# A change to a kernel

A Trainium2 kernel in raw Bass. Each change is traced through the code before it is run; then its result is given, and at the end why.

## The inputs

From the reference program:

~~~python
kernel_name = 'mk_adj_resnorm_d4_adj_r2_c87d3d'
~~~

The reference program's inputs, by name, type and shape:

~~~text
x: float32 [128, 64, 384]
adj: float32 [128, 64, 64]
L0_gnn_Wq: float32 [384, 384]
L0_gnn_Wk: float32 [384, 384]
L0_gnn_Wv: float32 [384, 384]
L0_gnn_bv: float32 [384]
L0_gnn_Wo: float32 [384, 384]
L0_gnn_bo: float32 [384]
L1_gnn_Wq: float32 [384, 384]
L1_gnn_bq: float32 [384]
L1_gnn_Wk: float32 [384, 384]
L1_gnn_bk: float32 [384]
L1_gnn_Wv: float32 [384, 384]
L1_gnn_bv: float32 [384]
L1_gnn_beta: float32 []
L2_gnn_Wl: float32 [2, 384, 384]
L2_gnn_bl: float32 [2, 384]
L2_gnn_Ws: float32 [2, 384, 384]
L2_gnn_bs: float32 [2, 384]
L2_gnn_Wr: float32 [2, 384, 384]
L2_gnn_br: float32 [2, 384]
L2_gnn_ln_w: float32 [2, 384]
L2_gnn_ln_b: float32 [2, 384]
L3_gnn_Wq: float32 [384, 384]
L3_gnn_Wk: float32 [384, 384]
L3_gnn_Wv: float32 [384, 384]
L3_gnn_bv: float32 [384]
L3_gnn_Wo: float32 [384, 384]
L3_gnn_bo: float32 [384]
~~~

## The kernel

This version passes the check below. Parts that the changes do not touch are left out, as marked.

~~~python
from contextlib import ExitStack
import concourse.bass as bass
from concourse import mybir
F32 = mybir.dt.float32
F32R = mybir.dt.float32r
ALU = mybir.AluOpType
ACT = mybir.ActivationFunctionType
AX = mybir.AxisListType
P = 128
NODES = 64
D = 384
KT = D // P
HEADS = 12
PAIRS = HEADS // 2
GPU = P // NODES
UNITS = 4
ROWS = P * UNITS
LN_EPS = 1e-5
LN_EPS_INNER = 1e-12
MASKED = -9000000000000000.0
SPLIT = ((0, 0), (1, 0), (0, 1))
def counted(value):
    return not isinstance(value, int) or value > 0
def inside(index, count):
    return not isinstance(index, int) or 0 <= index < count
def over_groups(eng, groups, group):
    pairs = groups // 2
    for par in range(2):
        group(par, 0, par)
    with eng.Fori(1, pairs - 1) as pair:
        for par in range(2):
            group(pair * 2 + par, pair, par)
    for par in range(2):
        group(groups - 2 + par, pairs - 1, par)
class Shared:
    def __init__(self, nc, ctx, first_mats):
        def sb(name, shape, dt=F32):
            return ctx.enter_context(nc.sbuf_tensor(name, shape, dt))
        self.ones = sb("ones", [P, P])
        self.ident = sb("ident", [P, P])
        self.pick = sb("pick", [P, P], F32R)
        self.mhalf = sb("mhalf", [P, 1])
        self.epst = sb("epst", [P, 1])
        self.epsi = sb("epsi", [P, 1])
        self.v2 = [sb(f"v2{b}", [P, UNITS * GPU, PAIRS, 64]) for b in range(2)]
        self.k4 = [sb(f"k4{b}", [P, GPU, KT, 4, NODES]) for b in range(2)]
        self.raw = [sb(f"raw{m}", [P, KT, D]) for m in range(4)]
        self.s_raw = [nc.alloc_semaphore(f"s_raw{m}") for m in range(4)]
        self.loads = [0] * 4
        c_const = nc.alloc_semaphore("c_const")
        c_zero = nc.alloc_semaphore("c_zero")
        c_pick = nc.alloc_semaphore("c_pick")
        with nc.Block() as block:
            @block.sync
            def _(sp):
                self.load(sp, first_mats)
            @block.gpsimd
            def _(pool):
                nc.gpsimd.memset(self.ones[:, :], 1.0).then_inc(c_const, 1)
                nc.gpsimd.memset(self.mhalf[:, :], -0.5).then_inc(c_const, 1)
                nc.gpsimd.memset(self.epst[:, :], LN_EPS).then_inc(c_const, 1)
                nc.gpsimd.memset(self.epsi[:, :], LN_EPS_INNER).then_inc(c_const, 1)
                pool.wait_ge(c_const, 4)
                nc.gpsimd.affine_select(out=self.ident[:, :], in_=self.ones[:, :], compare_op=ALU.is_equal, fill=0.0,
                                        base=0, pattern=[[-1, P]], channel_multiplier=1).then_inc(c_const, 1)
                for b in range(2):
                    nc.gpsimd.memset(self.k4[b][:, :, :, :, :], 0.0).then_inc(c_zero, 1)
            @block.vector
            def _(dve):
                nc.vector.memset(self.pick[:, :].bitcast(F32), 0.0).then_inc(c_pick, 1)
                dve.wait_ge(c_pick, 1)
                dve.wait_ge(c_const, 4)
                for row in (0, 32):
                    nc.vector.tensor_copy(self.pick[row:row + 1, :], self.ones[row:row + 1, :]).then_inc(c_const, 1)
                for b in range(2):
                    nc.vector.memset(self.v2[b][:, :, :, :], 0.0).then_inc(c_zero, 1)
    def load(self, sp, mats, free=None):
        for m, mat in enumerate(mats):
# ... lines 79 to 82 left out
class Pass:
    def __init__(self, nc, ctx, tag):
        self.nc, self.ctx, self.tag, self.sems = nc, ctx, tag, []
    def sb(self, name, shape, dt=F32):
        return self.ctx.enter_context(self.nc.sbuf_tensor(f"{self.tag}_{name}", shape, dt))
    def ps(self, name, shape):
        return self.ctx.enter_context(self.nc.psum_tensor(f"{self.tag}_{name}", shape, F32))
    def sem(self, name):
        self.sems.append(self.nc.alloc_semaphore(f"{self.tag}_{name}"))
        return self.sems[-1]
def attention_pass(nc, tag, src, dst, adj, weights, scale, transposed, wo, bv, bo, beta, edge_factor, groups,
                   shared, next_mats):
    units = groups * UNITS
    mats, row_bias_cols = weights
    NM = len(mats)
# ... lines 98 to 100 left out
    dst_u = dst.rearrange("(i u p) d -> i u p d", u=UNITS, p=P)
    with ExitStack() as ctx:
        a = Pass(nc, ctx, tag)
        W = [a.sb(f"w{m}", [P, 2, KT, D], F32R) for m in range(NM)]
        ident, raw, s_raw = shared.ident, shared.raw, shared.s_raw
        mhalf, epst = shared.mhalf, shared.epst
        loaded = [16 * n for n in shared.loads]
        bvs = a.sb("bvs", [P, PAIRS, 64])
        bos = a.sb("bos", [P, D])
        qkb = a.sb("qkb", [P, 2, KT])
        betas = a.sb("betas", [P, 1])
        xa = a.sb("xa", [P, UNITS, D])
        xT = [a.sb(f"xT{b}", [P, 2, KT, ROWS], F32R) for b in range(2)]
        edge = [a.sb(f"edge{b}", [P, UNITS, NODES]) for b in range(2)]
        off = a.sb("off", [P, UNITS, NODES])
        sbias = [a.sb(f"sbias{b}", [P, UNITS, NODES]) for b in range(2)]
        qT = [a.sb(f"qT{b}", [P, KT, ROWS]) for b in range(2)]
        kT = [a.sb(f"kT{b}", [P, KT, ROWS]) for b in range(2)]
        v2, k4 = shared.v2, shared.k4
        sc = [a.sb(f"sc{b}", [P, HEADS, NODES]) for b in range(2)]
        pr = [a.sb(f"pr{b}", [P, HEADS, NODES]) for b in range(2)]
        st = [a.sb(f"st{b}", [P, 6, HEADS]) for b in range(2)]
        pT = [a.sb(f"pT{b}", [P, PAIRS, P]) for b in range(2)]
        oT = [a.sb(f"oT{b}", [P, 2, KT, P], F32R if wo else F32) for b in range(2)]
        xr = [a.sb(f"xr{b}", [P, D]) for b in range(2)]
        res = [a.sb(f"res{b}", [P, D]) for b in range(2)]
        ln = [a.sb(f"ln{b}", [P, 10]) for b in range(2)]
        yo = [a.sb(f"yo{b}", [P, D]) for b in range(2)]
        ps_s = a.ps("ps_s", [P, 2 * 512])
        ps_t = a.ps("ps_t", [P, 2 * 512])
        ps_o = a.ps("ps_o", [P, 512])
        ps_y = a.ps("ps_y", [P, 512])
        ps_p = [a.ps(f"ps_p{b}", [P, 512]) for b in range(2)]
        ps_w = [*ps_p, ps_o, ps_y]
        s_small = a.sem("s_small")
        c_zero = a.sem("c_zero")
        pe_w, act_w, dve_w = a.sem("pe_w"), a.sem("act_w"), a.sem("dve_w")
        s_xa = a.sem("s_xa")
        s_edge = [a.sem(f"s_edge{b}") for b in range(2)]
        s_xr = [a.sem(f"s_xr{b}") for b in range(2)]
        s_out = [a.sem(f"s_out{b}") for b in range(2)]
        pe_x, pe_p, pe_s, pe_t, pe_o, pe_y = (a.sem(x) for x in ("pe_x", "pe_p", "pe_s", "pe_t", "pe_o", "pe_y"))
        act_x, act_qk, act_v, act_e, act_pT, act_o = (
            a.sem(x) for x in ("act_x", "act_qk", "act_v", "act_e", "act_pT", "act_o"))
        dve_x, dve_off, dve_bias, dve_k4, dve_sc, dve_mx, dve_mn, dve_sum, dve_inv, dve_o = (
            a.sem(x) for x in ("dve_x", "dve_off", "dve_bias", "dve_k4", "dve_sc", "dve_mx", "dve_mn",
                               "dve_sum", "dve_inv", "dve_o"))
        dve_m0, dve_rinv, dve_res, dve_bn, dve_mv, dve_y = (
            a.sem(x) for x in ("dve_m0", "dve_rinv", "dve_res", "dve_bn", "dve_mv", "dve_y"))
        pool_sub, pool_p, pool_ve, pool_rs, pool_v, pool_xr = (
            a.sem(x) for x in ("pool_sub", "pool_p", "pool_ve", "pool_rs", "pool_v", "pool_xr"))
        n_small = 2 + (bo is not None) + (2 if row_bias_cols else 0) + (beta is not None)
        steps = NM * KT
        AHEAD = (("q", 0), ("x", 0), ("q", 1), ("q", 2), ("x", 1), ("k", 0), ("k", 1), ("k", 2), ("x", 2),
                 ("v", 0), ("v", 1), ("v", 2), ("v", 3))
        BETWEEN = (((), (0,), (1, 2)), ((), (3,), (4, 5)), ((6,), (7,), (8, 9)), ((10,), (11,), (12,)))
        def exists(i, pos):
            return inside(i + (2 if AHEAD[pos][0] == "x" else 1), groups)
        def bank_of(par, pos):
            return ps_p[(par + pos) % 2]
# ... lines 161 to 169 left out
        def _(sp):
            sp.dma_start(xa[:, :, :], src_g[0]).then_inc(s_xa, 16)
            sp.wait_ge(c_zero, 1)
            for odd in range(2):
                heads = bv.rearrange("(a h o d) -> a h o d", a=1, o=2, d=32)[:, :, odd, :]
                sp.dma_start(bvs[64 * odd:64 * odd + 64, :, 32 * odd:32 * odd + 32],
                             heads.to_broadcast([64, PAIRS, 32])).then_inc(s_small, 16)
            if bo is not None:
                sp.dma_start(bos[:, :], bo.rearrange("(a d) -> a d", a=1).to_broadcast([P, D])).then_inc(s_small, 16)
            for j, b in enumerate(row_bias_cols or ()):
                sp.dma_start(qkb[:, j, :], b.rearrange("(t p) -> p t", p=P),
                             allow_slow_non_contiguous=True).then_inc(s_small, 16)
            if beta is not None:
                sp.dma_start(betas[:, :], beta.to_broadcast([P, 1])).then_inc(s_small, 16)
            sp.dma_start(edge[0][:, :, :], adj_g[0]).then_inc(s_edge[0], 16)
            sp.wait_ge(pe_x, KT)
            sp.dma_start(xa[:, :, :], src_g[1]).then_inc(s_xa, 16)
            shared.load(sp, next_mats, lambda m: sp.wait_ge(dve_w, KT * min(m + 1, NM)))
            def store(n, i, s):
                if inside(n, units):
                    sp.wait_ge(dve_y, n + 1)
                    sp.dma_start(dst_u[i, s], yo[s % 2][:, :]).then_inc(s_out[s % 2], 16)
            def group(i, pair, par):
                for s in range(UNITS):
                    n = i * UNITS + s
                    if s == 0 and inside(i + 1, groups):
                        if counted((i - 1) * UNITS + UNITS):
                            sp.wait_ge(dve_sc, (i - 1) * UNITS + UNITS)
                        sp.dma_start(edge[1 - par][:, :, :], adj_g[i + 1]).then_inc(s_edge[1 - par], 16)
                    if s == 0 and inside(i + 2, groups):
                        sp.wait_ge(pe_x, KT * (i + 2))
                        sp.dma_start(xa[:, :, :], src_g[i + 2]).then_inc(s_xa, 16)
                    if counted(n - 1):
                        sp.wait_ge(dve_res, n - 1)
                    sp.dma_start(xr[s % 2][:, :], src_u[i, s]).then_inc(s_xr[s % 2], 16)
                    if s >= 2:
                        store(n - 2, i, s - 2)
                    else:
                        store(n - 2, i - 1, s + 2)
            over_groups(sp, groups, group)
            store(units - 2, groups - 1, 2)
            store(units - 1, groups - 1, 3)
            for b in range(2):
                sp.wait_ge(s_out[b], 16 * (units // 2))
        @block.gpsimd
        def _(pool):
            def rstd(n, b):
                if inside(n, units):
                    pool.wait_ge(dve_mv, n + 1)
                    nc.gpsimd.tensor_tensor(ln[b][:, 8:9], ln[b][:, 7:8], epst[:, :], ALU.add).then_inc(pool_ve, 1)
                    pool.wait_ge(pool_ve, n + 1)
                    nc.gpsimd.tensor_tensor(ln[b][:, 9:10], ln[b][:, 8:9], mhalf[:, :], ALU.pow).then_inc(pool_rs, 1)
            def value_bias(n, par, s):
                pool.wait_ge(act_v, n + 1)
                got = v2[par][:, GPU * s:GPU * s + GPU, :, :]
                nc.gpsimd.tensor_tensor(got, got, bvs[:, :, :].unsqueeze(1).to_broadcast([P, GPU, PAIRS, 64]),
                                        ALU.add).then_inc(pool_v, 1)
            def output_bias(n, count, b):
                if not inside(n, units) or bo is None:
                    return
                pool.wait_ge(s_xr[b], 16 * (count + 1))
                nc.gpsimd.tensor_tensor(xr[b][:, :], xr[b][:, :], bos[:, :], ALU.add).then_inc(pool_xr, 1)
            pool.wait_ge(s_small, 16 * n_small)
            def group(i, pair, par):
                for s in range(UNITS):
                    n, b = i * UNITS + s, s % 2
                    rstd(n - 2, b)
                    pool.wait_ge(dve_mx, n + 1)
                    if counted(2 * (n - 1)):
                        pool.wait_ge(pe_t, 2 * (n - 1))
                    nc.gpsimd.tensor_tensor(pr[b][:, :, :], sc[b][:, :, :],
                                            st[b][:, 0, :].unsqueeze(2).to_broadcast([P, HEADS, NODES]),
                                            ALU.subtract).then_inc(pool_sub, 1)
                    value_bias(n, par, s)
                    output_bias(n - 1, pair * 4 + 2 * par + (s - 1) // 2, (s - 1) % 2)
                    pool.wait_ge(dve_rinv, n + 1)
                    nc.gpsimd.tensor_tensor(pr[b][:, :, :], pr[b][:, :, :],
                                            st[b][:, 5, :].unsqueeze(2).to_broadcast([P, HEADS, NODES]),
                                            ALU.mult).then_inc(pool_p, 1)
            over_groups(pool, groups, group)
            output_bias(units - 1, units // 2 - 1, 1)
            rstd(units - 2, 0)
            rstd(units - 1, 1)
        @block.tensor
        def _(pe):
            if transposed:
                for m in range(NM):
                    pe.wait_ge(s_raw[m], loaded[m])
                    for t in range(KT):
# ... lines 259 to 261 left out
                        for o in range(KT):
                            last = nc.tensor.transpose(ps_w[step % 4][:, o * P:(o + 1) * P],
                                                       raw[m][:, o, t * P:(t + 1) * P], ident[:, :])
                        last.then_inc(pe_w, 1)
            def rows_T(g, t, bank):
                for u in range(UNITS):
                    last = nc.tensor.transpose(bank[:, u * P:(u + 1) * P], xa[:, u, t * P:(t + 1) * P], ident[:, :])
                last.then_inc(pe_x, 1)
            def ahead(i, par, pos):
                if not exists(i, pos):
# ... lines 272 to 274 left out
                if kind == "x":
                    if counted(KT * (at + 2) + o + 1):
                        pe.wait_ge(dve_x, KT * (at + 2) + o + 1)
                elif kind == "v":
                    if counted(UNITS * (at + 1) + o + 1):
                        pe.wait_ge(act_v, UNITS * (at + 1) + o + 1)
                else:
                    if counted(6 * (at + 1) + (3 if kind == "k" else 0) + o + 1):
                        pe.wait_ge(act_qk, 6 * (at + 1) + (3 if kind == "k" else 0) + o + 1)
                kind, o = AHEAD[pos]
                if kind == "x":
# ... lines 286 to 288 left out
                pe.wait_ge(act_x, KT * (i + 2))
                pe.wait_ge(dve_x, KT * (i + 2))
                rows = xT[1 - par]
                if kind == "v":
                    for c, (l, r) in enumerate(SPLIT):
                        for t in range(KT):
                            last = nc.tensor.matmul(bank[:, :D], rows[:, l, t, o * P:(o + 1) * P], W[2][:, r, t, :],
                                                    start=c + t == 0, stop=c == 2 and t == KT - 1)
                else:
                    m = "qk".index(kind)
                    for c, (l, r) in enumerate(SPLIT):
                        for t in range(KT):
                            last = nc.tensor.matmul(bank[:, :], W[m][:, l, t, o * P:(o + 1) * P], rows[:, r, t, :],
                                                    start=c + t == 0, stop=c == 2 and t == KT - 1)
                last.then_inc(pe_p, 1)
            def scores(n, par, s):
                if not inside(n, units):
                    return
                pe.wait_ge(dve_k4, n + 1)
                if counted(n):
                    pe.wait_ge(dve_sc, n)
                for t in range(KT):
                    for g in range(GPU):
                        c = s * P + g * NODES
                        last = nc.tensor.matmul(ps_s[g * NODES:(g + 1) * NODES, t * 256:(t + 1) * 256],
                                                qT[par][:, t, c:c + NODES], k4[s % 2][:, g, t, :, :],
                                                start=True, stop=True)
                last.then_inc(pe_s, 1)
            def probs_T(n, b):
                if not inside(n, units):
                    return
                pe.wait_ge(pool_p, n + 1)
                for h in range(PAIRS):
                    if h in (0, 4):
                        if counted(2 * n - 1 + (h == 4)):
                            pe.wait_ge(act_pT, 2 * n - 1 + (h == 4))
                    last = nc.tensor.transpose(ps_t[:, h * P:(h + 1) * P], pr[b][:, 2 * h:2 * h + 2, :], ident[:, :])
                    if h in (3, 5):
                        last.then_inc(pe_t, 1)
            def values(n, par, s):
                if not inside(n, units):
                    return
                pe.wait_ge(act_pT, 2 * (n + 1))
                pe.wait_ge(pool_v, n + 1)
                if counted(n):
                    pe.wait_ge(act_o, n)
                if wo:
                    if counted(n):
                        pe.wait_ge(dve_o, n)
                for h in range(PAIRS):
                    for g in range(GPU):
                        r = 64 * (h % 2)
                        last = nc.tensor.matmul(ps_o[r:r + 64, (h // 2) * P + g * NODES:(h // 2) * P + (g + 1) * NODES],
                                                v2[par][:, GPU * s + g, h, :], pT[s % 2][:, h, g * NODES:(g + 1) * NODES],
                                                start=True, stop=True)
                last.then_inc(pe_o, 1)
            def output(n, b):
                if not inside(n, units):
                    return
                pe.wait_ge(act_o, n + 1)
                if counted(n):
                    pe.wait_ge(dve_res, n)
                if wo:
                    pe.wait_ge(dve_o, n + 1)
                    for c, (l, r) in enumerate(SPLIT):
                        for t in range(KT):
                            last = nc.tensor.matmul(ps_y[:, :D], oT[b][:, l, t, :], W[3][:, r, t, :],
                                                    start=c + t == 0, stop=c == 2 and t == KT - 1)
                else:
                    for t in range(KT):
                        last = nc.tensor.transpose(ps_y[:, t * P:(t + 1) * P], oT[b][:, 0, t, :], ident[:, :])
                last.then_inc(pe_y, 1)
            pe.wait_ge(s_xa, 16)
            pe.wait_ge(dve_w, steps)
            for t in range(KT):
                if t == 2:
                    pe.wait_ge(dve_x, 1)
                rows_T(0, t, bank_of(1, t - 3))
            for pos in range(len(AHEAD)):
                ahead(-1, 1, pos)
            def fill(i, par, s, c):
                for pos in BETWEEN[s][c]:
                    ahead(i, par, pos)
            def group(i, pair, par):
                for s in range(UNITS):
                    n = i * UNITS + s
                    ppar, ps = (par, s - 1) if s else (1 - par, UNITS - 1)
                    scores(n, par, s)
                    fill(i, par, s, 0)
                    probs_T(n - 1, ps % 2)
                    fill(i, par, s, 1)
                    values(n - 1, ppar, ps)
                    fill(i, par, s, 2)
                    output(n - 1, ps % 2)
            over_groups(pe, groups, group)
            probs_T(units - 1, 1)
            values(units - 1, 1, UNITS - 1)
            output(units - 1, 1)
        @block.scalar
        def _(act):
            for step in range(steps):
                m, t = divmod(step, KT)
                if transposed:
                    act.wait_ge(pe_w, step + 1)
                    nc.scalar.activation(W[m][:, 0, t, :], ps_w[step % 4][:, :D], ACT.Copy).then_inc(act_w, 1)
                else:
                    act.wait_ge(s_raw[m], loaded[m])
                    nc.scalar.activation(W[m][:, 0, t, :], raw[m][:, t, :], ACT.Copy).then_inc(act_w, 1)
            if row_bias_cols:
                act.wait_ge(s_small, 16 * n_small)
            def rows_T(g, gpar, t, bank):
                act.wait_ge(pe_x, KT * g + t + 1)
                nc.scalar.activation(xT[gpar][:, 0, t, :], bank[:, :], ACT.Copy).then_inc(act_x, 1)
            def taken(g, gpar, idx, bank):
                act.wait_ge(pe_p, 10 * g + idx + 1)
                if idx < 6:
                    m, o = divmod(idx, 3)
                    if inside(g - 2, groups):
                        if counted(UNITS * (g - 1)):
                            act.wait_ge(pe_s, UNITS * (g - 1))
                        if counted(UNITS * (g - 1)):
                            act.wait_ge(dve_k4, UNITS * (g - 1))
                    out = (qT, kT)[m][gpar][:, o, :]
                    if row_bias_cols:
                        i = nc.scalar.activation(out, bank[:, :], ACT.Identity, bias=qkb[:, m, o:o + 1])
                    else:
                        i = nc.scalar.activation(out, bank[:, :], ACT.Copy)
                    i.then_inc(act_qk, 1)
                else:
                    u = idx - 6
                    if counted(UNITS * (g - 2) + u + 1):
                        act.wait_ge(pe_o, UNITS * (g - 2) + u + 1)
                    for g2 in range(GPU):
                        for odd in range(2):
                            got = bank[g2 * NODES:(g2 + 1) * NODES, :D].rearrange("p (h o d) -> p h o d", o=2, d=32)
                            i = nc.scalar.activation(v2[gpar][64 * odd:64 * odd + 64, GPU * u + g2, :, 32 * odd:32 * odd + 32],
# ... lines 425 to 433 left out
            def fill(i, par, s, c):
                for pos in BETWEEN[s][c]:
                    ahead(i, par, pos)
# ... lines 437 to 440 left out
            def probs_T(n, b):
                if not inside(n, units):
                    return
                for half, (lo, hi) in enumerate(((0, 4), (4, 6))):
                    act.wait_ge(pe_t, 2 * n + half + 1)
                    if counted(n - 1):
                        act.wait_ge(pe_o, n - 1)
                    nc.scalar.activation(pT[b][:, lo:hi, :], ps_t[:, lo * P:hi * P].rearrange("p (h q) -> p h q", q=P),
                                         ACT.Copy).then_inc(act_pT, 1)
            def exp(n, b):
                act.wait_ge(pool_sub, n + 1)
                nc.scalar.activation(pr[b][:, :, :], pr[b][:, :, :], ACT.Exp).then_inc(act_e, 1)
            def values(n, b):
                if not inside(n, units):
                    return
                act.wait_ge(pe_o, n + 1)
                if counted(n - 1):
                    act.wait_ge(pe_y, n - 1)
                if wo:
                    if counted(n - 1):
                        act.wait_ge(dve_o, n - 1)
                nc.scalar.activation(oT[b][:, 0, :, :], ps_o[:, :D].rearrange("p (t q) -> p t q", q=P),
                                     ACT.Copy).then_inc(act_o, 1)
            def group(i, pair, par):
                for s in range(UNITS):
# ... lines 466 to 485 left out
        def _(dve):
            nc.vector.memset(bvs[:, :, :], 0.0).then_inc(c_zero, 1)
            for step in range(steps):
                m, t = divmod(step, KT)
                dve.wait_ge(act_w, step + 1)
                got = ps_w[step % 4][:, :D] if transposed else raw[m][:, t, :]
                nc.vector.tensor_tensor(W[m][:, 1, t, :], got, W[m][:, 0, t, :].bitcast(F32),
                                        ALU.subtract).then_inc(dve_w, 1)
            def rows_T(g, gpar, t, bank):
                dve.wait_ge(act_x, KT * g + t + 1)
                nc.vector.tensor_tensor(xT[gpar][:, 1, t, :], bank[:, :], xT[gpar][:, 0, t, :].bitcast(F32),
                                        ALU.subtract).then_inc(dve_x, 1)
            def fill(i, par, s):
                for chunk in BETWEEN[s]:
                    for pos in chunk:
                        kind, t = AHEAD[pos]
                        if kind == "x" and exists(i, pos):
                            rows_T(i + 2, par, t, bank_of(par, pos))
            def edges(g, pair, gpar):
                if not inside(g, groups):
                    return
                dve.wait_ge(s_edge[gpar], 16 * (pair + 1))
                if beta is not None:
                    dve.wait_ge(dve_bias, g)
                    nc.vector.tensor_scalar(off[:, :, :], edge[gpar][:, :, :], 0.0, MASKED, ALU.is_le, ALU.mult).then_inc(dve_off, 1)
                    dve.wait_ge(dve_off, g + 1)
                    nc.vector.scalar_tensor_tensor(out=sbias[gpar][:, :, :], in0=edge[gpar][:, :, :], scalar=betas[:, 0:1],
                                                   in1=off[:, :, :], op0=ALU.mult, op1=ALU.add).then_inc(dve_bias, 1)
                else:
                    nc.vector.tensor_scalar(sbias[gpar][:, :, :], edge[gpar][:, :, :], edge_factor, 0.0, ALU.mult, ALU.add).then_inc(dve_bias, 1)
            def spread(n, i, par, s):
                if not inside(n, units):
                    return
                dve.wait_ge(act_qk, 6 * (i + 1))
                if counted(n - 1):
                    dve.wait_ge(pe_s, n - 1)
                for j in range(4):
                    q = slice(32 * j, 32 * j + 32)
                    got = kT[par][q, :, s * P:(s + 1) * P].rearrange("p t (g k) -> p g t k", g=GPU)
                    last = nc.vector.tensor_copy(k4[s % 2][q, :, :, j, :], got)
                last.then_inc(dve_k4, 1)
            def softmax_max(n, par, s):
                b = s % 2
                dve.wait_ge(pe_s, n + 1)
                dve.wait_ge(dve_bias, ni[0] + 1)
                if counted(n - 1):
                    dve.wait_ge(pool_sub, n - 1)
                nc.vector.scalar_tensor_tensor(
                    out=sc[b][:, :, :], in0=ps_s[:, :HEADS * NODES].rearrange("p (h k) -> p h k", k=NODES), scalar=scale,
                    in1=sbias[par][:, s, :].unsqueeze(1).to_broadcast([P, HEADS, NODES]), op0=ALU.mult, op1=ALU.add,
                ).then_inc(dve_sc, 1)
                dve.wait_ge(dve_sc, n + 1)
                if counted(n - 1):
                    dve.wait_ge(pool_p, n - 1)
                nc.vector.tensor_reduce(st[b][:, 0, :], sc[b][:, :, :], AX.X, ALU.max).then_inc(dve_mx, 1)
                if wo:
                    nc.vector.tensor_reduce(st[b][:, 1, :], sc[b][:, :, :], AX.X, ALU.min).then_inc(dve_mn, 1)
            def softmax_sum(n, s):
                b = s % 2
                dve.wait_ge(act_e, n + 1)
                nc.vector.tensor_reduce(st[b][:, 2, :], pr[b][:, :, :], AX.X, ALU.add).then_inc(dve_sum, 1)
                if wo:
                    dve.wait_ge(dve_mn, n + 1)
                    dve.wait_ge(dve_mx, n + 1)
                    nc.vector.scalar_tensor_tensor(out=st[b][:, 3, :], in0=st[b][:, 1, :], scalar=-1.0, in1=st[b][:, 0, :],
                                                   op0=ALU.mult, op1=ALU.max).then_inc(dve_m0, 1)
                    dve.wait_ge(dve_sum, n + 1)
                    nc.vector.reciprocal(st[b][:, 4, :], st[b][:, 2, :]).then_inc(dve_inv, 1)
                    dve.wait_ge(dve_inv, n + 1)
                    dve.wait_ge(dve_m0, n + 1)
                    nc.vector.scalar_tensor_tensor(out=st[b][:, 5, :], in0=st[b][:, 3, :], scalar=0.0, in1=st[b][:, 4, :],
                                                   op0=ALU.not_equal, op1=ALU.mult).then_inc(dve_rinv, 1)
                else:
                    dve.wait_ge(dve_sum, n + 1)
                    nc.vector.reciprocal(st[b][:, 5, :], st[b][:, 2, :]).then_inc(dve_rinv, 1)
            def low_part(n, b):
                if not inside(n, units) or not wo:
                    return
                dve.wait_ge(act_o, n + 1)
                nc.vector.tensor_tensor(oT[b][:, 1, :, :], ps_o[:, :D].rearrange("p (t q) -> p t q", q=P),
                                        oT[b][:, 0, :, :].bitcast(F32), ALU.subtract).then_inc(dve_o, 1)
            def residual(n, count, b):
                if not inside(n, units):
                    return
                dve.wait_ge(pe_y, n + 1)
                if bo is None:
                    dve.wait_ge(s_xr[b], 16 * (count + 1))
                else:
                    dve.wait_ge(pool_xr, n + 1)
                nc.vector.tensor_tensor(res[b][:, :], ps_y[:, :D], xr[b][:, :], ALU.add).then_inc(dve_res, 1)
                dve.wait_ge(dve_res, n + 1)
                nc.vector.bn_stats(ln[b][:, 0:6], res[b][:, :]).then_inc(dve_bn, 1)
                dve.wait_ge(s_small, 16)
                dve.wait_ge(dve_bn, n + 1)
                nc.vector.bn_aggr(ln[b][:, 6:8], ln[b][:, 0:6]).then_inc(dve_mv, 1)
            def normed(n, count, b):
                if not inside(n, units):
                    return
                dve.wait_ge(pool_rs, n + 1)
                dve.wait_ge(dve_mv, n + 1)
                if counted(16 * count):
                    dve.wait_ge(s_out[b], 16 * count)
                nc.vector.tensor_scalar(yo[b][:, :], res[b][:, :], ln[b][:, 6:7], ln[b][:, 9:10], ALU.subtract,
                                        ALU.mult).then_inc(dve_y, 1)
            if row_bias_cols or beta is not None:
                dve.wait_ge(s_small, 16 * n_small)
            for t in range(KT):
                rows_T(0, 0, t, bank_of(1, t - 3))
            edges(0, 0, 0)
            fill(-1, 1, 0)
            fill(-1, 1, 1)
            fill(-1, 1, 2)
            spread(0, 0, 0, 0)
            fill(-1, 1, 3)
            ni = [0]
            def group(i, pair, par):
                ni[0] = i
                for s in range(UNITS):
                    n = i * UNITS + s
                    count = pair * 4 + 2 * par + s // 2 - 1
                    residual(n - 2, count, s % 2)
                    softmax_max(n, par, s)
                    normed(n - 2, count, s % 2)
                    if s < UNITS - 1:
                        spread(n + 1, i, par, s + 1)
                    else:
                        spread(n + 1, i + 1, 1 - par, 0)
                    if s == 2:
                        edges(i + 1, pair + (1 if par else 0), 1 - par)
                    low_part(n - 1, (s - 1) % 2)
                    softmax_sum(n, s)
                    fill(i, par, s)
            over_groups(dve, groups, group)
            low_part(units - 1, 1)
            for n in (units - 2, units - 1):
                residual(n, n // 2, n % 2)
# ... lines 622 to 624 left out
def digcn_pass(nc, tag, src, dst, adj, mats, row_biases, ln_scale, ln_shift, residual_src, groups, shared,
               next_mats):
    units = groups * UNITS
    LEFT, RIGHT, SELF = range(3)
# ... lines 629 to 634 left out
    with ExitStack() as ctx:
        a = Pass(nc, ctx, tag)
        W = [a.sb(f"w{m}", [P, 2, KT, D], F32R) for m in range(3)]
# ... lines 638 to 642 left out
        bias = a.sb("bias", [P, 3, D], F32R)
        gain = a.sb("gain", [P, D])
        shift = a.sb("shift", [P, D])
        after = a.sb("after", [P, P])
        before = a.sb("before", [P, P])
# ... lines 648 to 682 left out
        s_small, s_xa, c_zero, c_row, c_mask = (a.sem(x) for x in ("s_small", "s_xa", "c_zero", "c_row", "c_mask"))
# ... lines 684 to 687 left out
        dve_x, dve_h, dve_u, dve_mx, dve_sum, dve_inv, dve_dsum, dve_deps, dve_rs, dve_attn, dve_wide, dve_dg, dve_part = (
            a.sem(x) for x in ("dve_x", "dve_h", "dve_u", "dve_mx", "dve_sum", "dve_inv", "dve_dsum", "dve_deps",
                               "dve_rs", "dve_attn", "dve_wide", "dve_dg", "dve_part"))
        dve_c, dve_bn, dve_mv, dve_g, dve_o, dve_r, dve_bn2, dve_mv2, dve_y = (
            a.sem(x) for x in ("dve_c", "dve_bn", "dve_mv", "dve_g", "dve_o", "dve_r", "dve_bn2", "dve_mv2", "dve_y"))
# ... lines 693 to 702 left out
        def _(sp):
            sp.dma_start(xa[:, :, :], src_g[0]).then_inc(s_xa, 16)
            sp.dma_start(edge[0][:, :, :], adj_g[0]).then_inc(s_edge[0], 16)
            for j, b in enumerate(row_biases):
                for row in (0, 32):
                    sp.dma_start(brow[row:row + 1, j, :], b).then_inc(s_small, 16)
            sp.dma_start(gain[:, :], ln_scale.to_broadcast([P, D])).then_inc(s_small, 16)
            sp.dma_start(shift[:, :], ln_shift.to_broadcast([P, D])).then_inc(s_small, 16)
            sp.wait_ge(pe_x, KT)
            sp.dma_start(xa[:, :, :], src_g[1]).then_inc(s_xa, 16)
            shared.load(sp, next_mats, lambda m: sp.wait_ge(dve_w, KT * min(m + 1, 3)))
            def store(n, i, s):
                if inside(n, units):
                    sp.wait_ge(dve_y if ends else act_y, n + 1)
                    sp.dma_start(dst_u[i, s], yo[s % 2][:, :]).then_inc(s_out[s % 2], 16)
            def group(i, pair, par):
                for s in range(UNITS):
                    n = i * UNITS + s
                    if s == 1 and inside(i + 1, groups):
                        if counted(i):
                            sp.wait_ge(pool_d, i)
                        sp.dma_start(edge[1 - par][:, :, :], adj_g[i + 1]).then_inc(s_edge[1 - par], 16)
                    if s == 1 and inside(i + 2, groups):
                        sp.wait_ge(pe_x, KT * (i + 2))
                        sp.dma_start(xa[:, :, :], src_g[i + 2]).then_inc(s_xa, 16)
                    if ends:
                        if counted(n - 1):
                            sp.wait_ge(dve_r, n - 1)
                        sp.dma_start(xr[s % 2][:, :], res_u[i, s]).then_inc(s_xr[s % 2], 16)
                    if s >= 2:
                        store(n - 2, i, s - 2)
                    else:
                        store(n - 2, i - 1, s + 2)
            over_groups(sp, groups, group)
            store(units - 2, groups - 1, 2)
            store(units - 1, groups - 1, 3)
            for b in range(2):
                sp.wait_ge(s_out[b], 16 * (units // 2))
        @block.gpsimd
        def _(pool):
            nc.gpsimd.affine_select(out=after[:, :], in_=ones[:, :], compare_op=ALU.is_gt, fill=0.0,
                                    base=0, pattern=[[-1, P]], channel_multiplier=1).then_inc(c_mask, 1)
            nc.gpsimd.affine_select(out=before[:, :], in_=ones[:, :], compare_op=ALU.is_gt, fill=0.0,
                                    base=0, pattern=[[1, P]], channel_multiplier=-1).then_inc(c_mask, 1)
            nc.gpsimd.tensor_tensor(same[:, :], ident[:, 0:NODES], ident[:, NODES:P], ALU.add).then_inc(c_mask, 1)
            def attention(g, gpar, step):
                if not inside(g, groups):
                    return
                if step == 0:
                    pool.wait_ge(dve_mx, g + 1)
                    nc.gpsimd.tensor_tensor(u1[:, :, :], u0[:, :, :], st[:, 0, :].unsqueeze(2).to_broadcast([P, UNITS, NODES]),
                                            ALU.subtract).then_inc(pool_sub, 1)
                elif step == 1:
                    pool.wait_ge(dve_inv, g + 1)
                    nc.gpsimd.tensor_tensor(u3[:, :, :], u2[:, :, :], st[:, 2, :].unsqueeze(2).to_broadcast([P, UNITS, NODES]),
                                            ALU.mult).then_inc(pool_p, 1)
                    pool.wait_ge(pool_p, g + 1)
                    pool.wait_ge(s_edge[gpar], 16 * (gpair(g, gpar) + 1))
                    nc.gpsimd.tensor_tensor(u4[:, :, :], u3[:, :, :], edge[gpar][:, :, :], ALU.mult).then_inc(pool_d, 1)
                elif step == 2:
                    pool.wait_ge(dve_attn, g + 1)
                    pool.wait_ge(c_mask, masks)
                    nc.gpsimd.tensor_tensor(u6[:, :, :], u5[:, :, :], same[:, :].unsqueeze(1).to_broadcast([P, UNITS, NODES]),
                                            ALU.mult).then_inc(pool_pick, 1)
                else:
                    for m in range(2):
                        pool.wait_ge(act_a, 2 * g + m + 1)
                        nc.gpsimd.tensor_tensor(aT[gpar][:, m, 1, :, :], part[m][:, :, :],
                                                aT[gpar][:, m, 0, :, :].bitcast(F32), ALU.subtract).then_inc(pool_a, 1)
            def gpair(g, gpar):
                return g // 2 if isinstance(g, int) else pi[0] + (1 if gpar == 0 else 0)
            pi = [0]
            def rstd(n, b, eps, at, ready, ve, rs):
                if inside(n, units):
                    pool.wait_ge(ready, n + 1)
                    nc.gpsimd.tensor_tensor(ln[b][:, at + 2:at + 3], ln[b][:, at + 1:at + 2], eps[:, :], ALU.add).then_inc(ve, 1)
                    pool.wait_ge(ve, n + 1)
                    nc.gpsimd.tensor_tensor(ln[b][:, at + 3:at + 4], ln[b][:, at + 2:at + 3], mhalf[:, :], ALU.pow).then_inc(rs, 1)
            for step in range(4):
                attention(0, 0, step)
            def group(i, pair, par):
                pi[0] = pair
                for s in range(UNITS):
                    n = i * UNITS + s
                    if ends:
                        rstd(n - 2, s % 2, epst, 16, dve_mv2, pool_ve2, pool_rs2)
                    rstd(n - 1, (s - 1) % 2, epsi, 6, dve_mv, pool_ve, pool_rs)
                    for step in ((), (0,), (1, 2), (3,))[s]:
                        attention(i + 1, 1 - par, step)
            over_groups(pool, groups, group)
            rstd(units - 1, 1, epsi, 6, dve_mv, pool_ve, pool_rs)
            if ends:
                rstd(units - 2, 0, epst, 16, dve_mv2, pool_ve2, pool_rs2)
                rstd(units - 1, 1, epst, 16, dve_mv2, pool_ve2, pool_rs2)
# ... lines 797 to 808 left out
            def rows_T(g, tiles=range(KT)):
                if not inside(g, groups):
                    return
                pe.wait_ge(s_xa, 16 * (g + 1))
                for t in tiles:
                    if counted(KT * g + t):
                        pe.wait_ge(dve_x, KT * g + t)
                    for u in range(UNITS):
                        last = nc.tensor.transpose(ps_x[:, u * P:(u + 1) * P], xa[:, u, t * P:(t + 1) * P], ident[:, :])
                    last.then_inc(pe_x, 1)
# ... lines 819 to 909 left out
            def rows_T(g, gpar, tiles=range(KT)):
                if not inside(g, groups):
                    return
                for t in tiles:
                    act.wait_ge(pe_x, KT * g + t + 1)
                    nc.scalar.activation(hT[gpar][:, 0, t, :], ps_x[:, :], ACT.Copy).then_inc(act_x, 1)
# ... lines 916 to 986 left out
            def rows_T(g, gpar, tiles=range(KT)):
                if not inside(g, groups):
                    return
                for t in tiles:
                    dve.wait_ge(act_x, KT * g + t + 1)
                    nc.vector.tensor_tensor(hT[gpar][:, 1, t, :], ps_x[:, :], hT[gpar][:, 0, t, :].bitcast(F32),
                                            ALU.subtract).then_inc(dve_x, 1)
# ... lines 994 to 1074 left out
            def normed(n, count, b):
                if not inside(n, units) or not ends:
                    return
                dve.wait_ge(pool_rs2, n + 1)
                if counted(16 * count):
                    dve.wait_ge(s_out[b], 16 * count)
                nc.vector.tensor_scalar(yo[b][:, :], c3[b][:, :], ln[b][:, 16:17], ln[b][:, 19:20], ALU.subtract,
                                        ALU.mult).then_inc(dve_y, 1)
# ... lines 1083 to 1113 left out
def graph_layers(nc, ins, out):
    def flat(name):
        return ins[name].rearrange("b n d -> (b n) d")
    x, adj = flat("x"), flat("adj")
    groups = x.shape[0] // ROWS
    kept = [nc.dram_tensor(f"rows{k}", (x.shape[0], D), F32, kind="Internal").ap() for k in range(4)]
# ... lines 1120 to 1126 left out
    shared = Shared(nc, ctx, w0)
# ... lines 1128 to 1139 left out
_INS = (["x", "adj"] + [f"L0_gnn_{k}" for k in ("Wq", "Wk", "Wv", "bv", "Wo", "bo")]
# ... lines 1141 to 1143 left out
def kernel(**inputs):
# ... lines 1145 to 1149 left out
    for name in _INS:
# ... lines 1151 to 1154 left out
        ins[name] = nc.dram_tensor(f"in_{name}", a.shape, mybir.dt.from_np(a.dtype), kind="ExternalInput").ap()
    out = nc.dram_tensor("out", tuple(inputs["x"].shape), F32, kind="ExternalOutput").ap()
# ... lines 1157 to 1159 left out
~~~

## The check

Each version is built for the chip and then run in the instruction-level simulator with its race detector on. The run must end, and the outputs must be finite and agree with the reference within bounds. A version can fail by a data race, a semaphore race, a deadlock, NaN or inf, wrong values, a read of memory that it has not written, or a refusal by the build. The simulator fills memory that was never written with NaN and refuses most reads of bytes that still belong to an earlier tile. The race detector takes semaphore waits and drains, with what follows from them, as order. Queue order serves between TensorE's matmuls and transposes, except in the row-tile case below; on another engine it does not order a compute instruction's write after an earlier compute instruction's read, whatever the distance. It also counts as data races, when nothing orders them, two engines on one PSUM bank and 32-partition quadrant, reads included; two matmuls from different row tiles of one tiling mode into one bank and quadrant; and two Pool instructions in which different Q7 cores both read or both write the same 16 partitions, the cores being counted from each operand's start partition. A wait on an engine's compute instruction covers its earlier compute instructions. Most reads of SBUF or PSUM bytes last written under another tensor's name are refused, padding included.

## Change 1, to the kernel above

~~~diff
--- before.py
+++ after.py
@@ -17,6 +17,7 @@
 ROWS = P * UNITS
 LN_EPS = 1e-5
 LN_EPS_INNER = 1e-12
+HEAD_STEP = 84
 MASKED = -9000000000000000.0
 SPLIT = ((0, 0), (1, 0), (0, 1))
 def counted(value):
@@ -43,13 +44,14 @@
         self.epst = sb("epst", [P, 1])
         self.epsi = sb("epsi", [P, 1])
         self.v2 = [sb(f"v2{b}", [P, UNITS * GPU, PAIRS, 64]) for b in range(2)]
-        self.k4 = [sb(f"k4{b}", [P, GPU, KT, 4, NODES]) for b in range(2)]
+        self.even_odd = sb("even_odd", [P, 2])
         self.raw = [sb(f"raw{m}", [P, KT, D]) for m in range(4)]
         self.s_raw = [nc.alloc_semaphore(f"s_raw{m}") for m in range(4)]
         self.loads = [0] * 4
         c_const = nc.alloc_semaphore("c_const")
         c_zero = nc.alloc_semaphore("c_zero")
         c_pick = nc.alloc_semaphore("c_pick")
+        c_heads = nc.alloc_semaphore("c_heads")
         with nc.Block() as block:
             @block.sync
             def _(sp):
@@ -63,8 +65,10 @@
                 pool.wait_ge(c_const, 4)
                 nc.gpsimd.affine_select(out=self.ident[:, :], in_=self.ones[:, :], compare_op=ALU.is_equal, fill=0.0,
                                         base=0, pattern=[[-1, P]], channel_multiplier=1).then_inc(c_const, 1)
-                for b in range(2):
-                    nc.gpsimd.memset(self.k4[b][:, :, :, :, :], 0.0).then_inc(c_zero, 1)
+                nc.gpsimd.memset(self.even_odd[:, :], 0.0).then_inc(c_heads, 1)
+                pool.wait_ge(c_heads, 1)
+                for head in range(4):
+                    nc.gpsimd.memset(self.even_odd[32 * head:32 * head + 32, head % 2:head % 2 + 1], 1.0).then_inc(c_heads, 1)
             @block.vector
             def _(dve):
                 nc.vector.memset(self.pick[:, :].bitcast(F32), 0.0).then_inc(c_pick, 1)
@@ -107,7 +111,6 @@
         loaded = [16 * n for n in shared.loads]
         bvs = a.sb("bvs", [P, PAIRS, 64])
         bos = a.sb("bos", [P, D])
-        qkb = a.sb("qkb", [P, 2, KT])
         betas = a.sb("betas", [P, 1])
         xa = a.sb("xa", [P, UNITS, D])
         xT = [a.sb(f"xT{b}", [P, 2, KT, ROWS], F32R) for b in range(2)]
@@ -115,8 +118,10 @@
         off = a.sb("off", [P, UNITS, NODES])
         sbias = [a.sb(f"sbias{b}", [P, UNITS, NODES]) for b in range(2)]
         qT = [a.sb(f"qT{b}", [P, KT, ROWS]) for b in range(2)]
-        kT = [a.sb(f"kT{b}", [P, KT, ROWS]) for b in range(2)]
-        v2, k4 = shared.v2, shared.k4
+        k2 = [a.sb(f"k2{b}", [P, KT, 2, ROWS]) for b in range(2)]
+        v2, even_odd = shared.v2, shared.even_odd
+        qkb = a.sb("qkb", [P, 2, KT])
+        kbm = a.sb("kbm", [P, 2, KT])
         sc = [a.sb(f"sc{b}", [P, HEADS, NODES]) for b in range(2)]
         pr = [a.sb(f"pr{b}", [P, HEADS, NODES]) for b in range(2)]
         st = [a.sb(f"st{b}", [P, 6, HEADS]) for b in range(2)]
@@ -127,6 +132,7 @@
         ln = [a.sb(f"ln{b}", [P, 10]) for b in range(2)]
         yo = [a.sb(f"yo{b}", [P, D]) for b in range(2)]
         ps_s = a.ps("ps_s", [P, 2 * 512])
+        logits = ps_s[:, 8:8 + HEADS * HEAD_STEP].rearrange("p (h x) -> p h x", x=HEAD_STEP)
         ps_t = a.ps("ps_t", [P, 2 * 512])
         ps_o = a.ps("ps_o", [P, 512])
         ps_y = a.ps("ps_y", [P, 512])
@@ -142,8 +148,8 @@
         pe_x, pe_p, pe_s, pe_t, pe_o, pe_y = (a.sem(x) for x in ("pe_x", "pe_p", "pe_s", "pe_t", "pe_o", "pe_y"))
         act_x, act_qk, act_v, act_e, act_pT, act_o = (
             a.sem(x) for x in ("act_x", "act_qk", "act_v", "act_e", "act_pT", "act_o"))
-        dve_x, dve_off, dve_bias, dve_k4, dve_sc, dve_mx, dve_mn, dve_sum, dve_inv, dve_o = (
-            a.sem(x) for x in ("dve_x", "dve_off", "dve_bias", "dve_k4", "dve_sc", "dve_mx", "dve_mn",
+        dve_x, dve_off, dve_bias, dve_kb, dve_sc, dve_mx, dve_mn, dve_sum, dve_inv, dve_o = (
+            a.sem(x) for x in ("dve_x", "dve_off", "dve_bias", "dve_kb", "dve_sc", "dve_mx", "dve_mn",
                                "dve_sum", "dve_inv", "dve_o"))
         dve_m0, dve_rinv, dve_res, dve_bn, dve_mv, dve_y = (
             a.sem(x) for x in ("dve_m0", "dve_rinv", "dve_res", "dve_bn", "dve_mv", "dve_y"))
@@ -301,18 +307,22 @@
                             last = nc.tensor.matmul(bank[:, :], W[m][:, l, t, o * P:(o + 1) * P], rows[:, r, t, :],
                                                     start=c + t == 0, stop=c == 2 and t == KT - 1)
                 last.then_inc(pe_p, 1)
-            def scores(n, par, s):
+            def scores_may(n, i, s):
                 if not inside(n, units):
                     return
-                pe.wait_ge(dve_k4, n + 1)
+                if s == 0:
+                    pe.wait_ge(act_qk, 6 * (i + 1))
                 if counted(n):
                     pe.wait_ge(dve_sc, n)
+            def scores(n, par, s):
                 for t in range(KT):
                     for g in range(GPU):
-                        c = s * P + g * NODES
-                        last = nc.tensor.matmul(ps_s[g * NODES:(g + 1) * NODES, t * 256:(t + 1) * 256],
-                                                qT[par][:, t, c:c + NODES], k4[s % 2][:, g, t, :, :],
-                                                start=True, stop=True)
+                        for r in range(2):
+                            c, q = s * P + g * NODES, slice(64 * r, 64 * r + 64)
+                            h = PAIRS * r + 2 * t
+                            last = nc.tensor.matmul(logits[g * NODES:(g + 1) * NODES, h:h + 2, :NODES],
+                                                    qT[par][q, t, c:c + NODES], k2[par][q, t, :, c:c + NODES],
+                                                    start=True, stop=True)
                 last.then_inc(pe_s, 1)
             def probs_T(n, b):
                 if not inside(n, units):
@@ -335,12 +345,13 @@
                 if wo:
                     if counted(n):
                         pe.wait_ge(dve_o, n)
-                for h in range(PAIRS):
-                    for g in range(GPU):
-                        r = 64 * (h % 2)
-                        last = nc.tensor.matmul(ps_o[r:r + 64, (h // 2) * P + g * NODES:(h // 2) * P + (g + 1) * NODES],
-                                                v2[par][:, GPU * s + g, h, :], pT[s % 2][:, h, g * NODES:(g + 1) * NODES],
-                                                start=True, stop=True)
+                for t in range(KT):
+                    for r in range(2):
+                        for g in range(GPU):
+                            last = nc.tensor.matmul(ps_o[64 * r:64 * r + 64, t * P + g * NODES:t * P + (g + 1) * NODES],
+                                                    v2[par][:, GPU * s + g, 2 * t + r, :],
+                                                    pT[s % 2][:, KT * r + t, g * NODES:(g + 1) * NODES],
+                                                    start=True, stop=True)
                 last.then_inc(pe_o, 1)
             def output(n, b):
                 if not inside(n, units):
@@ -379,7 +390,12 @@
                     fill(i, par, s, 1)
                     values(n - 1, ppar, ps)
                     fill(i, par, s, 2)
+                    if s < UNITS - 1:
+                        scores_may(n + 1, i, s + 1)
+                    else:
+                        scores_may(n + 1, i + 1, 0)
                     output(n - 1, ps % 2)
+            scores_may(0, 0, 0)
             over_groups(pe, groups, group)
             probs_T(units - 1, 1)
             values(units - 1, 1, UNITS - 1)
@@ -396,6 +412,7 @@
                     nc.scalar.activation(W[m][:, 0, t, :], raw[m][:, t, :], ACT.Copy).then_inc(act_w, 1)
             if row_bias_cols:
                 act.wait_ge(s_small, 16 * n_small)
+                act.wait_ge(dve_kb, 2)
             def rows_T(g, gpar, t, bank):
                 act.wait_ge(pe_x, KT * g + t + 1)
                 nc.scalar.activation(xT[gpar][:, 0, t, :], bank[:, :], ACT.Copy).then_inc(act_x, 1)
@@ -406,13 +423,19 @@
                     if inside(g - 2, groups):
                         if counted(UNITS * (g - 1)):
                             act.wait_ge(pe_s, UNITS * (g - 1))
-                        if counted(UNITS * (g - 1)):
-                            act.wait_ge(dve_k4, UNITS * (g - 1))
-                    out = (qT, kT)[m][gpar][:, o, :]
-                    if row_bias_cols:
-                        i = nc.scalar.activation(out, bank[:, :], ACT.Identity, bias=qkb[:, m, o:o + 1])
+                    if m == 0:
+                        if row_bias_cols:
+                            i = nc.scalar.activation(qT[gpar][:, o, :], bank[:, :], ACT.Identity, bias=qkb[:, 0, o:o + 1])
+                        else:
+                            i = nc.scalar.activation(qT[gpar][:, o, :], bank[:, :], ACT.Copy)
                     else:
-                        i = nc.scalar.activation(out, bank[:, :], ACT.Copy)
+                        for j in range(2):
+                            if row_bias_cols:
+                                i = nc.scalar.activation(k2[gpar][:, o, j, :], bank[:, :], ACT.Identity,
+                                                         bias=kbm[:, j, o:o + 1], scale=even_odd[:, j:j + 1])
+                            else:
+                                i = nc.scalar.activation(k2[gpar][:, o, j, :], bank[:, :], ACT.Copy,
+                                                         scale=even_odd[:, j:j + 1])
                     i.then_inc(act_qk, 1)
                 else:
                     u = idx - 6
@@ -513,17 +536,6 @@
                                                    in1=off[:, :, :], op0=ALU.mult, op1=ALU.add).then_inc(dve_bias, 1)
                 else:
                     nc.vector.tensor_scalar(sbias[gpar][:, :, :], edge[gpar][:, :, :], edge_factor, 0.0, ALU.mult, ALU.add).then_inc(dve_bias, 1)
-            def spread(n, i, par, s):
-                if not inside(n, units):
-                    return
-                dve.wait_ge(act_qk, 6 * (i + 1))
-                if counted(n - 1):
-                    dve.wait_ge(pe_s, n - 1)
-                for j in range(4):
-                    q = slice(32 * j, 32 * j + 32)
-                    got = kT[par][q, :, s * P:(s + 1) * P].rearrange("p t (g k) -> p g t k", g=GPU)
-                    last = nc.vector.tensor_copy(k4[s % 2][q, :, :, j, :], got)
-                last.then_inc(dve_k4, 1)
             def softmax_max(n, par, s):
                 b = s % 2
                 dve.wait_ge(pe_s, n + 1)
@@ -531,7 +543,7 @@
                 if counted(n - 1):
                     dve.wait_ge(pool_sub, n - 1)
                 nc.vector.scalar_tensor_tensor(
-                    out=sc[b][:, :, :], in0=ps_s[:, :HEADS * NODES].rearrange("p (h k) -> p h k", k=NODES), scalar=scale,
+                    out=sc[b][:, :, :], in0=logits[:, :, :NODES], scalar=scale,
                     in1=sbias[par][:, s, :].unsqueeze(1).to_broadcast([P, HEADS, NODES]), op0=ALU.mult, op1=ALU.add,
                 ).then_inc(dve_sc, 1)
                 dve.wait_ge(dve_sc, n + 1)
@@ -589,13 +601,15 @@
                                         ALU.mult).then_inc(dve_y, 1)
             if row_bias_cols or beta is not None:
                 dve.wait_ge(s_small, 16 * n_small)
+            if row_bias_cols:
+                for j in range(2):
+                    nc.vector.tensor_scalar(kbm[:, j, :], qkb[:, 1, :], even_odd[:, j:j + 1], 0.0, ALU.mult, ALU.add).then_inc(dve_kb, 1)
             for t in range(KT):
                 rows_T(0, 0, t, bank_of(1, t - 3))
             edges(0, 0, 0)
             fill(-1, 1, 0)
             fill(-1, 1, 1)
             fill(-1, 1, 2)
-            spread(0, 0, 0, 0)
             fill(-1, 1, 3)
             ni = [0]
             def group(i, pair, par):
@@ -606,10 +620,6 @@
                     residual(n - 2, count, s % 2)
                     softmax_max(n, par, s)
                     normed(n - 2, count, s % 2)
-                    if s < UNITS - 1:
-                        spread(n + 1, i, par, s + 1)
-                    else:
-                        spread(n + 1, i + 1, 1 - par, 0)
                     if s == 2:
                         edges(i + 1, pair + (1 if par else 0), 1 - par)
                     low_part(n - 1, (s - 1) % 2)
~~~

### Trace

1. The hunks, in order.
 - `HEAD_STEP = 84` is a new constant.
 - Shared `k4` (two buffers) goes and `even_odd` [128, 2] arrives, with semaphore `c_heads`.
 - Pool's `k4` memsets become one full memset of `even_odd`, a wait, and four 32-partition memsets.
 - `kT` becomes `k2` [P, KT, 2, ROWS], `qkb` moves, and `kbm` [P, 2, KT] is new.
 - `logits` is a view of `ps_s`; `dve_k4` becomes `dve_kb`.
 - PE `scores` is split into waits (`scores_may`) and matmuls over 64-row halves; `values` takes the pairs of `pT` in another order.
 - `scores_may` is called before `output`, and once before the loop.
 - ACT waits `dve_kb`; `taken` writes k twice with a mask as scale and drops its `dve_k4` wait.
 - DVE loses `spread`, reads `logits`, and builds `kbm`.

2. Pool memsets. The full memset of `even_odd` gives partitions 32-47 to core 2. The memset at `32 * head` with head 1 gives them to core 0, so different cores write the same partitions. `pool.wait_ge(c_heads, 1)` stands between them. The four later memsets cover 0-31, 32-63, 64-95 and 96-127, which are disjoint. Result: column 0 is 1 on heads 0 and 2 of the tile, column 1 on heads 1 and 3, and 0 elsewhere. The wait also covers the earlier `affine_select`. The reads of `even_odd` come in the later pass block. What the end of a `Block` orders is not printed, and the Trainium skill does not say; `ident`, written by Pool in this same block and read by PE later, rests on the same boundary.

3. Removed `k4` memsets drop the local `c_zero` from four increments to two. No printed line waits for it; the pass's `c_zero` is another semaphore.

4. Space. Gone: `k4` 2 x 6144 B and `kT` 2 x 6144 B, 24576 B. New: `k2` 2 x 12288 B, 24576 B, plus 8 B and 24 B. With four weights the attention pass adds up to about 191704 B per partition against about 208 KiB usable. That fits.

5. PSUM geometry. Head position h starts at column 8 + 84h. Positions 0..5 cover 8 to 492; position 6 starts at 512; position 11 covers 932 to 996. The view ends at 1016, inside 1024. Question: do two row tiles share a bank? `q = slice(64 * r, ...)` makes r the row tile, and `h = PAIRS * r + 2 * t` gives r=0 positions 0, 2, 4 (each with its successor) and r=1 positions 6, 8, 10. Row tile 0 writes only the first bank and row tile 1 only the second, in every unit. `ps_s` takes two whole banks, and the eight banks sum 2+2+1+1+2. The two values of g are column tiles on partitions 0-63 and 64-127. No bank and quadrant sees both row tiles.

6. Operands of the score matmul. `lhsT` is [64, 64] at partition 64r; `rhs` is [64, 2, 64] at the same partitions; the output is [64, 2, 64] with a step of 84. Both inputs are F32 in SBUF and 128 columns stay in one bank. Every matmul is `start=True, stop=True`, so clearing bits over a bank loses no partial sum. Legal by the printed rules.

7. Head order. Partitions 64r..64r+63 of tile t hold heads 4t+2r and 4t+2r+1; `k2[..., j, :]` keeps only the j-th through `even_odd`. Position 6r+2t+j therefore holds head 4t+2r+j. Bias and softmax treat all positions alike. `probs_T` pair h holds positions 2h and 2h+1, so index 3r+t is real pair 2t+r. `values` takes `v2[..., 2 * t + r, :]` with `pT[..., KT * r + t, ...]` and writes rows 64r, tile t. For t=1, r=1: pair 3, `pT` index 4, rows 64-127, columns 128-255, as pair 3 went before. The permutation is undone.

8. Biased k. ACT computes `scale * in + bias`, hence mask * k + `kbm`, with `kbm` = mask * bias. DVE writes `kbm` after `s_small` reaches its total and increments `dve_kb` twice; ACT waits for 2. Only DVE increments it. Without row biases the call is `ACT.Copy` with a [128, 1] scale. The skill's ScalarE pages allow the scale as a per-partition pointer; they mention special operand handling for Copy without naming a ban. This stays a small build risk.

9. `act_qk` count. For k the loop makes two activations and `i.then_inc(act_qk, 1)` fires on the second only, so six per group remain. The first reader of the bank is earlier on ACT and is covered; PE reuses the bank only after that count.

10. Overwrite of `k2`. Group g writes the buffer of g-2. The readers are scores of units up to 4(g-1)-1, and `act.wait_ge(pe_s, UNITS * (g - 1))` stands before it. Does the increment on a row tile 1 matmul cover row tile 0? The skill's TensorE page says matmuls complete in program order, so one increment on the last tile is sound. The dropped `dve_k4` wait protected only `kT`, read by `spread`.

11. First reads of `k2`. `scores_may(0, 0, 0)` waits `act_qk` 6: all three o, both j, all 512 columns. At the end of group i it waits 6(i+2), the keys of group i+1. Units s=1..3 rely on the s=0 wait. Every byte is written first, under its own name.

12. Overwrite of `ps_s`. `scores_may(n+1)` waits `dve_sc` n+1, that is, softmax_max(n) has read both banks. In a middle trip, n=9: wait 10, then scores(10). At the last unit, n+1 = units returns. Across the loop edge the symbolic index counts as inside. No collision with DVE.

13. Deadlock from placing that wait before `output(n - 1)`? softmax_max(n) needs pe_s n+1, already issued in this trip, and pool_sub n-1. Before it DVE runs residual(n-2), which needs pe_y n-1 from the previous PE trip. DVE's previous trip needs act_o n-1, from `values(n - 2)`, and act_e n, from Pool's subtract. ACT `values(n-1)` waits only pe_y n-1. Nothing there needs output(n-1). For the `act_qk` 6(i+2) wait, the k products sit in `BETWEEN[1]` and `BETWEEN[2]`, before s=3; their takers wait pe_s 4i, already met. ACT's `ahead` and `group` bodies are left out, and their order is not guessed at. The printed waits form no cycle.

14. Waits lost with `spread`: `act_qk` 6(i+1) and `pe_s` n-1 on DVE. Suspicion: DVE rewrites that leaned on them. `res[b]` in residual(n-2) follows a read by normed(n-4), two trips back; `dve.wait_ge(dve_sc, n + 1)` in the softmax_max between (trip n-1) covers that read. `sbias` rewritten at s=2 is covered by the same self-wait. `xT` low parts follow `act_x`, which follows `pe_x` behind the old products. `sc` has `pool_sub`, `st` has `pool_p`. PE's lost `dve_k4` is replaced by `act_qk`, while `ps_y`, `ps_o` and `ps_t` keep their own waits.

15. DVE reads `logits[:, :, :NODES]`, [128, 12, 64]; the gap columns are never read, so unwritten PSUM does not enter. It is the only PSUM input.

16. Weighing: no certain fault was found. The riskiest new access is the 64-row score matmuls into `ps_s`, closed by `h = PAIRS * r + 2 * t` with the 512-column start of position 6. What remains is Copy with a pointer scale and the unseen ACT order. The forecast is a pass.

Verdict before the run: it passes the check (chance of passing: 88 in 100).

### Result

The version passed the check. It also gave the right result on a Trainium2 chip.

## Why change 1 passed

A near version failed with a semaphore race:

~~~text
SemaphoreRace: Pool (I-66) waits for semaphore $105 c_zero >= 1, which can be met by Pool (I-64) (incremented it to 1) and also by DVE (I-77) (incremented it to 2), DVE (I-78) (incremented it to 3): on hardware the wait may pass after either.
~~~

From that version to this one:

~~~diff
--- before.py
+++ after.py
@@ -66,6 +66,6 @@
                 nc.gpsimd.affine_select(out=self.ident[:, :], in_=self.ones[:, :], compare_op=ALU.is_equal, fill=0.0,
                                         base=0, pattern=[[-1, P]], channel_multiplier=1).then_inc(c_const, 1)
-                nc.gpsimd.memset(self.even_odd[:, :], 0.0).then_inc(c_zero, 1)
-                pool.wait_ge(c_zero, 1)
+                nc.gpsimd.memset(self.even_odd[:, :], 0.0).then_inc(c_heads, 1)
+                pool.wait_ge(c_heads, 1)
                 for head in range(4):
                     nc.gpsimd.memset(self.even_odd[32 * head:32 * head + 32, head % 2:head % 2 + 1], 1.0).then_inc(c_heads, 1)
@@ -308,9 +308,12 @@
                                                     start=c + t == 0, stop=c == 2 and t == KT - 1)
                 last.then_inc(pe_p, 1)
-            def scores(n, i, par, s):
+            def scores_may(n, i, s):
+                if not inside(n, units):
+                    return
                 if s == 0:
                     pe.wait_ge(act_qk, 6 * (i + 1))
                 if counted(n):
                     pe.wait_ge(dve_sc, n)
+            def scores(n, par, s):
                 for t in range(KT):
                     for g in range(GPU):
@@ -382,5 +385,5 @@
                     n = i * UNITS + s
                     ppar, ps = (par, s - 1) if s else (1 - par, UNITS - 1)
-                    scores(n, i, par, s)
+                    scores(n, par, s)
                     fill(i, par, s, 0)
                     probs_T(n - 1, ps % 2)
@@ -388,5 +391,10 @@
                     values(n - 1, ppar, ps)
                     fill(i, par, s, 2)
+                    if s < UNITS - 1:
+                        scores_may(n + 1, i, s + 1)
+                    else:
+                        scores_may(n + 1, i + 1, 0)
                     output(n - 1, ps % 2)
+            scores_may(0, 0, 0)
             over_groups(pe, groups, group)
             probs_T(units - 1, 1)
~~~

The place where this could most easily have broken is the zeroing of `even_odd` before its head memsets on Pool. `nc.gpsimd.memset(self.even_odd[:, :], 0.0)` and a memset starting at partition 32 give the same partitions to different Q7 cores, so the wait between them must mean that the first memset has finished.

In the passing version `c_heads` has a single increment that can bring it to 1: the later four come from Pool after the wait. The near version used `c_zero`, which DVE also raises with its two `v2` memsets. Those are ordered neither after Pool's wait nor after I-64, so `pool.wait_ge(c_zero, 1)` could be met by DVE's I-77 or I-78 while Pool's I-64 was still writing. The message names exactly that: wait I-66, increments I-64, I-77, I-78. The deciding rule comes from the message: a wait must not be satisfiable by an increment that is ordered neither after the wait nor after the increments it counts.

The other large risk, two row tiles in one PSUM bank, is closed by `h = PAIRS * r + 2 * t` with position 6 at column 8 + 6 x 84 = 512, so each row half keeps its own bank. The near version also had the score waits inside `scores`; its message does not concern them.

The trace in hindsight. The forecast was right. Step 2 decided the real risk: it saw different cores writing the same partitions and the wait between them, and step 3 counted the increments of `c_zero`, but neither said that `c_heads` has Pool alone as its source. Step 5 closed the bank risk; 512, 492, 996 and 1016 recount correctly. Step 4's 191704 B also recounts.

Step 13 is false in "ACT `values(n-1)` waits only pe_y n-1": by the printed code that call waits for `pe_o` n, `pe_y` n-2 and, with `wo`, `dve_o` n-2. None of these needs output(n-1), so the step's conclusion stands. Step 14 holds for `res`: normed(n-4) runs in trip n-2 after that trip's softmax_max, and the wait on `dve_sc` in trip n-1 comes later and covers it.

Steps 2 and 13 rested partly on unprinted text: the Block boundary, ACT's order. The result settles the Copy scale doubt.

To carry over. When a change adds a wait between two Pool memsets that different Q7 cores write, check that no other engine's unordered increments on that semaphore can meet the wait; a semaphore of its own closes it.
